# A change to a kernel

A Trainium2 kernel in Tile. Each change is traced through the code before it is run; then its result is given, and at the end why.

## The inputs

From the reference program:

~~~python
kernel_name = 'mk_recurrent_d1_jaxref_r4_6f8e87'
~~~

The reference program's inputs, by name, type and shape:

~~~text
L0_attn_x: float32 [4, 512, 512]
L0_attn_w_qkv: float32 [512, 1536]
L0_attn_w_out: float32 [512, 512]
L0_attn_q_gamma: float32 [32]
L0_attn_k_gamma: float32 [32]
L0_ffn_wq_gate: int32 [1408, 512]
L0_ffn_s_gate: float32 [1408]
L0_ffn_wq_up: int32 [1408, 512]
L0_ffn_s_up: float32 [1408]
L0_ffn_wq_down: int32 [512, 1408]
L0_ffn_s_down: float32 [512]
~~~

## The kernel

This version passes the check below.

~~~python
from contextlib import ExitStack
import numpy as np
import concourse.bass as bass
import concourse.tile as tile
from concourse import mybir
from concourse.bass import ts
from concourse.masks import make_identity
from concourse._compat import with_exitstack
F32 = mybir.dt.float32
F32R = mybir.dt.float32r
U32 = mybir.dt.uint32
I32 = mybir.dt.int32
AF = mybir.ActivationFunctionType
ALU = mybir.AluOpType
AX = mybir.AxisListType
PSUM = bass.MemoryType.PSUM
P = 128
B, N, D = 4, 512, 512
NH, HD = 16, 32
HID = 1408
NT = N // P
NC = D // P
NF = HID // P
HPG = P // HD
LN_EPS = 1e-5
RMS_EPS = 1e-6
THETA = 10000.0
ZERO_POINT = 128.0
BIG = 1e30
EXACT_MAX = 4096.0
def rope_table():
    exponent = np.arange(0, HD, 2, dtype=np.float32) / np.float32(HD)
    inv_freq = np.float32(1.0) / np.float32(THETA) ** exponent
    freqs = np.arange(N, dtype=np.float32)[:, None] * inv_freq[None, :]
    emb = np.concatenate((freqs, freqs), axis=-1)
    sign = np.where(np.arange(HD) < HD // 2, -1.0, 1.0).astype(np.float32)
    k = np.stack((np.cos(emb), np.sin(emb) * sign), axis=1)
    q = k * np.float32(-1.0 / np.sqrt(HD))
    return np.ascontiguousarray(np.stack((q, k), axis=1).astype(np.float32))
@with_exitstack
def interleaved(
    ctx: ExitStack,
    tc: tile.TileContext,
    x: bass.AP,
    w_qkv: bass.AP,
    w_out: bass.AP,
    q_gamma: bass.AP,
    k_gamma: bass.AP,
    wq_gate: bass.AP,
    s_gate: bass.AP,
    wq_up: bass.AP,
    s_up: bass.AP,
    wq_down: bass.AP,
    s_down: bass.AP,
    rope: bass.AP,
    out: bass.AP,
    wide: bass.AP,
):
    nc = tc.nc
    xf = x.rearrange("b t d -> (b t) d")
    of = out.rearrange("b t d -> (b t) d")
    const = ctx.enter_context(tc.tile_pool(name="const", bufs=1))
    seq = ctx.enter_context(tc.tile_pool(name="seq", bufs=1))
    two = ctx.enter_context(tc.tile_pool(name="two", bufs=2))
    xp = ctx.enter_context(tc.tile_pool(name="xp", bufs=NT))
    pp = ctx.enter_context(tc.tile_pool(name="pp", bufs=6))
    ptp = ctx.enter_context(tc.tile_pool(name="ptp", bufs=4))
    qp = ctx.enter_context(tc.tile_pool(name="qp", bufs=NT))
    tp_ = ctx.enter_context(tc.tile_pool(name="tmp", bufs=3))
    wk = ctx.enter_context(tc.tile_pool(name="wk", bufs=3))
    small = ctx.enter_context(tc.tile_pool(name="small", bufs=4))
    ps_a = ctx.enter_context(tc.tile_pool(name="ps_a", bufs=4, space=PSUM))
    ps_t = ctx.enter_context(tc.tile_pool(name="ps_t", bufs=2, space=PSUM))
    ps_v = ctx.enter_context(tc.tile_pool(name="ps_v", bufs=1, space=PSUM))
    ps_d = ctx.enter_context(tc.tile_pool(name="ps_d", bufs=1, space=PSUM))
    ctx.enter_context(tc.manual_schedule())
    def work(name):
        return wk.tile([P, N], F32, tag="wk", name=name)
    def bank_a(name):
        return ps_a.tile([P, 512], F32, tag="a", name=name)
    def bank_t(name):
        return ps_t.tile([P, 512], F32, tag="t", name=name)
    def heads(a):
        return a.rearrange("p (h d) -> p h d", d=HD)
    def copy(scalar, dst, src):
        if scalar:
            nc.scalar.copy(dst, src)
        else:
            nc.vector.tensor_copy(dst, src)
    x_tiles = {}
    def load_x(b, t):
        xt = xp.tile([P, D], F32, tag="x", name=f"x_{b}_{t}")
        nc.sync.dma_start(xt, xf[ts(b * NT + t, P), :])
        x_tiles[b, t] = xt
    half = HD // 2
    first = NF - 3 * (NC - 1)
    chunks = [list(range(first))] + [list(range(first + 3 * g, first + 3 * g + 3)) for g in range(NC - 1)]
    FC = 3
    ident = const.tile([P, P], F32, name="ident")
    make_identity(nc, ident)
    for t in range(NT):
        load_x(0, t)
    gam = work("gam")[:, 0 : 4 * HD].rearrange("p (a c d) -> p a c d", a=2, c=2)
    for i, g in enumerate((q_gamma, k_gamma)):
        nc.scalar.dma_start(gam[:, i, 0, :], g.partition_broadcast(P))
    tab = const.tile([P, NT, 2, 2, HD], F32, name="tab")
    nc.scalar.dma_start(tab, rope.rearrange("(t p) a c d -> p t a c d", p=P))
    wqkv = const.tile([P, NC, 3, NC, P], F32, name="wqkv")
    def load_wqkv(groups):
        for c in range(NC):
            nc.sync.dma_start(
                wqkv[:, c, :, groups, :],
                w_qkv[ts(c, P), :].rearrange("p (i g d) -> p i g d", i=3, g=NC)[:, :, groups, :],
            )
    load_wqkv(slice(0, 1))
    mask = const.tile([P, N], F32, name="mask")
    nc.gpsimd.memset(mask, 0.0)
    nc.gpsimd.affine_select(
        out=mask,
        in_=mask,
        compare_op=ALU.is_ge,
        fill=BIG,
        base=N - P,
        pattern=[[-1, N]],
        channel_multiplier=1,
    )
    wout = const.tile([P, NC, D], F32, name="wout")
    wgT = const.tile([P, NC, HID], F32R, name="wgT")
    wuT = const.tile([P, NC, HID], F32R, name="wuT")
    wdT = const.tile([P, NF, D], F32R, name="wdT")
    scales = const.tile([P, 2 * NF], F32, name="scales")
    def load_scales():
        srow = work("srow")
        at = 0
        for s in (s_gate, s_up):
            n = s.shape[0] // P
            nc.sync.dma_start(srow[at : at + n, 0:P], s.rearrange("(c p) -> c p", p=P))
            at += n
        return srow, at
    sdown = const.tile([P, D], F32, name="sdown")
    def prepare_scales(srow, at):
        tp = bank_t("sps")
        nc.tensor.transpose(tp[:, 0:at], srow[0:at, 0:P], ident[0:at, 0:at])
        nc.vector.tensor_copy(scales, tp[:, 0:at])
    def prepare_table():
        for lo, hi in ((0, half), (half, 0)):
            nc.vector.tensor_copy(gam[:, :, 1, lo : lo + half], gam[:, :, 0, hi : hi + half])
        tab_f = tab.rearrange("p t a c d -> p t (a c d)")
        gam_f = gam.rearrange("p a c d -> p (a c d)")
        nc.vector.tensor_tensor(
            tab_f, tab_f, gam_f.unsqueeze(1).to_broadcast([P, NT, 4 * HD]), ALU.mult
        )
    def preparations():
        down = 0
        for fs in chunks:
            for f in fs:
                for name, src, dst in (("g", wq_gate, wgT), ("u", wq_up, wuT)):
                    yield src[ts(f, P), :], NC, dst[:, :, ts(f, P)], f"{name}_{f}"
            while down <= fs[-1]:
                n = min(4, NF - down)
                for m in range(NC):
                    yield (
                        wq_down[ts(m, P), down * P : (down + n) * P],
                        n,
                        wdT[:, down : down + n, ts(m, P)],
                        f"d_{m}_{down}",
                    )
                down += n
    todo = list(preparations())
    n_prep = len(todo)
    largest = const.tile([P, n_prep], F32, name="largest")
    loaded, ready = [], []
    def load_weights(pool=xp, tag="x"):
        if todo:
            src, k, dst, name = todo.pop(0)
            raw = pool.tile([P, N], F32, tag=tag, name=f"w_{name}")[:, : k * P]
            nc.sync.dma_start(raw.bitcast(U32), src.bitcast(U32))
            loaded.append((raw, k, dst, name))
    def convert_weights():
        raw, k, dst, name = loaded.pop(0)
        nc.scalar.copy(raw, raw.bitcast(U32))
        ready.append((raw, k, dst, name))
    prepared = [0]
    def turn_weights():
        raw, k, dst, name = ready.pop(0)
        tp = bank_t(f"wt_{name}")
        for c in range(k):
            nc.tensor.transpose(tp[:, ts(c, P)], raw[:, ts(c, P)], ident)
        i = prepared[0]
        prepared[0] += 1
        nc.vector.tensor_scalar(
            dst,
            tp[:, : k * P].rearrange("p (c r) -> p c r", r=P),
            -ZERO_POINT,
            None,
            ALU.add,
            ALU.max,
            accum_out=largest[:, i : i + 1],
        )
    def weights(n):
        for _ in range(n):
            if ready:
                turn_weights()
        while loaded and len(ready) < 2:
            convert_weights()
        while todo and len(ready) + len(loaded) < NT:
            load_weights()
    def find_wide():
        assert prepared[0] == n_prep
        row = small.tile([P, 1], F32, tag="row", name="largest_row")
        nc.vector.tensor_reduce(row, largest, AX.X, ALU.max)
        tp = bank_t("largest_t")
        nc.tensor.transpose(tp[0:1, 0:P], row, ident)
        nc.vector.tensor_reduce(row[0:1, :], tp[0:1, 0:P], AX.X, ALU.max)
        nc.vector.tensor_single_scalar(wide, row[0:1, :], EXACT_MAX, ALU.is_gt)
    qT = seq.tile([P, N], F32, name="qT")
    kT = seq.tile([P, N], F32, name="kT")
    oT = seq.tile([P, NC, N], F32, name="oT")
    xnT = seq.tile([P, NC, N], F32, name="xnT")
    xh = seq.tile([P, NC, N], F32R, name="xh")
    xl = seq.tile([P, NC, N], F32R, name="xl")
    acc = seq.tile([P, NT, D], F32, name="acc")
    h = seq.tile([P, FC, 2, N], F32R, name="h")
    minus_half = const.tile([P, 2 * HPG], F32, name="minus_half")
    nc.gpsimd.memset(minus_half, -0.5)
    def inverse_root(dst, a, eps):
        nc.gpsimd.tensor_scalar_add(dst, a, eps)
        nc.gpsimd.tensor_tensor(dst, dst, minus_half[:, : dst.shape[-1]], ALU.pow)
    class Norm:
        def __init__(self, b):
            self.b = b
            self.mv = small.tile([P, NT, 2], F32, tag="mv", name=f"mv_{b}")
            self.rstd = small.tile([P, NT], F32, tag="ln_rstd", name=f"ln_rstd_{b}")
        def stats(self, t):
            st = small.tile([P, nc.vector.BN_STATS_DIM], F32, tag="st", name=f"st_{self.b}_{t}")
            nc.vector.bn_stats(st, x_tiles[self.b, t])
            nc.vector.bn_aggr(self.mv[:, t, :], st)
        def roots(self, ts_):
            inverse_root(self.rstd[:, ts_], self.mv[:, ts_, 1], LN_EPS)
        def apply(self, t):
            xt = x_tiles[self.b, t]
            nc.vector.tensor_scalar(
                xt, xt, self.mv[:, t, 0:1], self.rstd[:, t : t + 1], ALU.subtract, ALU.mult
            )
        def turn(self, t):
            tp = bank_t(f"xnt_{self.b}_{t}")
            for c in range(NC):
                nc.tensor.transpose(tp[:, ts(c, P)], x_tiles[self.b, t][:, ts(c, P)], ident)
            tp3 = tp.rearrange("p (c r) -> p c r", r=P)
            cols = ts(t, P)
            nc.scalar.copy(xnT[:, :, cols], tp3)
            nc.scalar.copy(xh[:, :, cols], tp3)
        def low(self, t):
            cols = ts(t, P)
            nc.gpsimd.tensor_tensor(
                xl[:, :, cols], xnT[:, :, cols], xh[:, :, cols].bitcast(F32), ALU.subtract
            )
    class Projection:
        def __init__(self, b, g):
            self.b, self.g = b, g
            self.v = two.tile([P, NT, P], F32, tag="v", name=f"v_{b}_{g}")
            self.banks, self.qk = {}, {}
        def product(self, t):
            bank = bank_a(f"qkv_{self.b}_{self.g}_{t}")[:, : 3 * P]
            for c in range(NC):
                nc.tensor.matmul(
                    bank.rearrange("p (i d) -> p i d", i=3),
                    lhsT=xnT[:, c, ts(t, P)],
                    rhs=wqkv[:, c, :, self.g, :],
                    start=(c == 0),
                    stop=(c == NC - 1),
                )
            self.banks[t] = bank
        def rotate(self, t):
            bank = self.banks[t]
            name = f"{self.b}_{self.g}_{t}"
            sq = tp_.tile([P, 2 * P], F32, tag="tmp", name=f"sq_{name}")
            nc.scalar.activation(sq, bank[:, : 2 * P], AF.Square)
            nc.scalar.copy(self.v[:, t, :], bank[:, 2 * P :])
            qk = qp.tile([P, 2 * P], F32, tag="qk", name=f"qk_{name}")
            qs = tp_.tile([P, 2 * P], F32, tag="tmp", name=f"qs_{name}")
            def four(a):
                return a.rearrange("p (i h d) -> p i h d", i=2, d=HD)
            def table(k, cols):
                a = tab[:, t, :, k, cols]
                return a.unsqueeze(2).to_broadcast([P, 2, HPG, a.shape[-1]])
            bank4 = four(bank[:, : 2 * P])
            nc.vector.tensor_tensor(four(qk), bank4, table(0, slice(0, HD)), ALU.mult)
            for lo, hi in ((0, half), (half, 0)):
                lo, hi = slice(lo, lo + half), slice(hi, hi + half)
                nc.vector.tensor_tensor(
                    four(qs)[:, :, :, lo], bank4[:, :, :, hi], table(1, lo), ALU.mult
                )
            ss = small.tile([P, 2 * HPG], F32, tag="ss", name=f"ss_{name}")
            nc.vector.tensor_reduce(ss, heads(sq), AX.X, ALU.add)
            nc.gpsimd.tensor_tensor(qk, qk, qs, ALU.add)
            inverse_root(ss, ss, HD * RMS_EPS)
            nc.gpsimd.tensor_tensor(
                heads(qk), heads(qk), ss.unsqueeze(2).to_broadcast([P, 2 * HPG, HD]), ALU.mult
            )
            self.qk[t] = qk
        def turn(self):
            for i, dst in enumerate((qT, kT)):
                tp = bank_t(f"qkt{i}_{self.b}_{self.g}")
                for t in range(NT):
                    nc.tensor.transpose(tp[:, ts(t, P)], self.qk[t][:, ts(i, P)], ident)
                copy(i == 0, dst, tp)
    class Step:
        def __init__(self, b, g, t, v, sums, pv):
            self.b, self.g, self.t, self.v, self.sums, self.pv = b, g, t, v, sums, pv
            self.keys = (t + 1) * P
            self.id = f"{b}_{g}_{t}"
            self.per = min(HPG, N // self.keys)
            self.rooms, self.probs, self.turned = [], [], []
        def scores(self):
            self.banks = []
            for j in range(HPG):
                bank = bank_a(f"sc_{self.id}_{j}")
                rows = slice(j * HD, (j + 1) * HD)
                nc.tensor.matmul(
                    bank[:, : self.keys],
                    lhsT=qT[rows, ts(self.t, P)],
                    rhs=kT[rows, : self.keys],
                    start=True,
                    stop=True,
                )
                self.banks.append(bank)
            self.least = small.tile([P, HPG], F32, tag="least", name=f"least_{self.id}")
        def probabilities(self, *js):
            for j in js:
                i = j % self.per
                if i == 0:
                    self.rooms.append(pp.tile([P, N], F32, tag="pr", name=f"pr_{self.id}_{j}"))
                pr = self.rooms[-1][:, i * self.keys : (i + 1) * self.keys]
                least = self.least[:, j : j + 1]
                nc.vector.tensor_tensor_reduce(
                    out=pr,
                    in0=self.banks[j][:, : self.keys],
                    in1=mask[:, N - self.keys :],
                    scale=float(HD),
                    scalar=3.0e38,
                    op0=ALU.add,
                    op1=ALU.min,
                    accum_out=least,
                )
                nc.scalar.activation(
                    pr,
                    pr,
                    AF.Exp,
                    bias=least,
                    scale=-1.0,
                    accum_out=self.sums[:, self.t, j : j + 1],
                )
                self.probs.append(pr)
        def turn(self, n, scalar):
            tp = bank_t(f"pt_{self.id}_{n}")
            pT = ptp.tile([P, N], F32, tag="pT", name=f"pT_{self.id}_{n}")
            for i in range(self.per):
                for k in range(self.t + 1):
                    nc.tensor.transpose(
                        tp[:, ts(i * (self.t + 1) + k, P)],
                        self.probs[n * self.per + i][:, ts(k, P)],
                        ident,
                    )
            used = self.per * self.keys
            copy(scalar, pT[:, :used], tp[:, :used])
            self.turned += [pT[:, i * self.keys : (i + 1) * self.keys] for i in range(self.per)]
        def values(self):
            for k in range(self.t + 1):
                for j in range(HPG):
                    nc.tensor.matmul(
                        self.pv[j * HD : (j + 1) * HD, ts(self.t, P)],
                        lhsT=self.v[:, k, ts(j, HD)],
                        rhs=self.turned[j][:, ts(k, P)],
                        start=(k == 0),
                        stop=(k == self.t),
                    )
        def spread_sums(self):
            nc.vector.reciprocal(self.sums, self.sums)
            self.spread = work(f"spread_{self.id}")
            nc.gpsimd.tensor_copy(
                heads(self.spread),
                self.sums.rearrange("p t j -> p (t j)")
                .unsqueeze(2)
                .to_broadcast([P, NT * HPG, HD]),
            )
        def turn_sums(self):
            tp = bank_t(f"rt_{self.id}")
            for t in range(NT):
                nc.tensor.transpose(tp[:, ts(t, P)], self.spread[:, ts(t, P)], ident)
            self.rT = work(f"rT_{self.id}")
            nc.scalar.copy(self.rT, tp)
        def divide(self):
            nc.vector.tensor_tensor(oT[:, self.g, :], self.pv, self.rT, ALU.mult)
    def steps(b, g, v):
        sums = small.tile([P, NT, HPG], F32, tag="sums", name=f"sums_{b}_{g}")
        pv = ps_v.tile([P, N], F32, tag="pv", name=f"pv_{b}_{g}")
        return [Step(b, g, t, v, sums, pv) for t in range(NT)]
    def hidden(b, f, i):
        bank = bank_a(f"h{i}_{b}_{f}")
        w = (wgT, wuT)[i]
        for c in range(NC):
            for a in (xh, xl):
                nc.tensor.matmul(
                    bank,
                    lhsT=w[:, c, ts(f, P)],
                    rhs=a[:, c, :],
                    start=(c == 0 and a is xh),
                    stop=(c == NC - 1 and a is xl),
                )
        return bank
    def gate(b, f, bank):
        sil = work(f"sil_{b}_{f}")
        nc.scalar.activation(sil, bank, AF.Silu, scale=scales[:, f : f + 1])
        return sil
    def gated(sil, f, bank, to):
        up = scales[:, NF + f : NF + f + 1]
        nc.vector.scalar_tensor_tensor(sil, bank, up, sil, ALU.mult, ALU.mult)
        nc.scalar.copy(to[:, 0, :], sil)
        nc.gpsimd.tensor_tensor(to[:, 1, :], sil, to[:, 0, :].bitcast(F32), ALU.subtract)
    def contract(b, g, t):
        bank = ps_d.tile([P, D], F32, tag="dn", name=f"dn_{b}_{g}_{t}")
        fs = chunks[g]
        for i, f in enumerate(fs):
            for a in range(2):
                nc.tensor.matmul(
                    bank,
                    lhsT=h[:, i, a, ts(t, P)],
                    rhs=wdT[:, f, :],
                    start=(i == 0 and a == 0),
                    stop=(f == fs[-1] and a == 1),
                )
        def add():
            at = acc[:, t, :]
            if g == 0:
                nc.vector.tensor_copy(at, bank)
            else:
                nc.vector.tensor_tensor(at, bank, at, ALU.add)
            if g == NC - 1:
                nc.gpsimd.tensor_tensor(at, at, sdown, ALU.mult)
        return add
    class Result:
        def __init__(self, b):
            self.b, self.gates, self.x = b, [], {}
        def gate(self):
            for t in range(NT):
                o = xp.tile([P, D], F32, tag="x", name=f"o_{self.b}_{t}")
                nc.scalar.activation(o, acc[:, t, :], AF.Silu)
                self.gates.append(o)
        def load(self, t):
            self.x[t] = work(f"xr_{self.b}_{t}")
            nc.sync.dma_start(self.x[t], xf[ts(self.b * NT + t, P), :])
        def project(self, t):
            self.bank = bank_a(f"so_{self.b}_{t}")
            for g in range(NC):
                nc.tensor.matmul(
                    self.bank,
                    lhsT=oT[:, g, ts(t, P)],
                    rhs=wout[:, g, :],
                    start=(g == 0),
                    stop=(g == NC - 1),
                )
        def store(self, t):
            o = self.gates[t]
            nc.vector.tensor_tensor(o, self.bank, o, ALU.mult)
            nc.gpsimd.tensor_tensor(o, o, self.x[t], ALU.add)
            nc.sync.dma_start(of[ts(self.b * NT + t, P), :], o)
    def hidden_window(b, g, last, fresh, result):
        if result is not None:
            result.gate()
        def drain(i):
            if last is not None:
                last.turn(i, scalar=False)
                last.turn(i + 1, scalar=True)
        fills = [
            lambda: drain(0),
            lambda: drain(2),
            lambda: (last.spread_sums() if last is not None else None, fresh.turn()),
        ]
        for i, f in enumerate(chunks[g]):
            bank = hidden(b, f, 0)
            sil = gate(b, f, bank)
            if fills:
                fills.pop(0)()
            bank = hidden(b, f, 1)
            gated(sil, f, bank, h[:, i])
            if fills:
                fills.pop(0)()
            if b == 0:
                weights(2)
        if last is not None:
            last.turn_sums()
            last.values()
    def attention_window(b, g, last, s, fresh, norm, stats, result):
        def turned(t):
            if norm is not None:
                norm.turn(t)
                norm.low(t)
        def project(t):
            if fresh is not None:
                fresh.product(t)
        def rotate(t):
            if fresh is not None:
                fresh.rotate(t)
            if stats is not None:
                if t < 2:
                    stats.stats(2 * t)
                    stats.stats(2 * t + 1)
                else:
                    if t == 2:
                        stats.roots(slice(0, NT))
                    stats.apply(2 * t - 4)
                    stats.apply(2 * t - 3)
        def beside(t):
            if b == 0:
                weights(2)
            if result is not None:
                result.project(t)
                result.store(t)
        s[0].scores()
        s[0].probabilities(0, 1, 2, 3)
        add = contract(b, g, 0)
        turned(0)
        s[1].scores()
        add()
        s[1].probabilities(0, 1, 2, 3)
        if last is not None:
            last.divide()
        add = contract(b, g, 1)
        s[0].turn(0, scalar=False)
        project(0)
        add()
        s[0].values()
        rotate(0)
        turned(1)
        beside(0)
        add = contract(b, g, 2)
        s[2].scores()
        add()
        s[2].probabilities(0, 1, 2, 3)
        s[1].turn(0, scalar=True)
        s[1].turn(1, scalar=False)
        project(1)
        s[1].values()
        rotate(1)
        turned(2)
        beside(1)
        add = contract(b, g, 3)
        s[3].scores()
        add()
        s[3].probabilities(0, 1)
        s[2].turn(0, scalar=True)
        s[3].probabilities(2)
        s[2].turn(1, scalar=False)
        s[3].probabilities(3)
        project(2)
        s[2].turn(2, scalar=True)
        s[2].turn(3, scalar=False)
        rotate(2)
        turned(3)
        beside(2)
        project(3)
        s[2].values()
        rotate(3)
        beside(3)
    units = [(b, g) for b in range(B) for g in range(NC)]
    def prologue():
        norm, fresh = Norm(0), Projection(0, 0)
        for _ in range(6):
            load_weights(pp, "pr")
        scales_in = load_scales()
        load_wqkv(slice(1, NC))
        nc.sync.dma_start(sdown, s_down.partition_broadcast(P))
        for t in range(NT):
            norm.stats(t)
            norm.roots(slice(t, t + 1))
            if t:
                norm.apply(t - 1)
                norm.turn(t - 1)
        norm.apply(NT - 1)
        norm.turn(NT - 1)
        prepare_table()
        for t in range(NT):
            norm.low(t)
        fresh.product(0)
        fresh.rotate(0)
        convert_weights()
        convert_weights()
        for t in range(1, NT):
            fresh.product(t)
            weights(2)
            fresh.rotate(t)
        prepare_scales(*scales_in)
        return fresh
    fresh, last, norm = prologue(), None, None
    for u, (b, g) in enumerate(units):
        result = Result(b - 1) if g == 0 and b else None
        hidden_window(b, g, last, fresh, result)
        if result is not None:
            for t in range(NT):
                result.load(t)
        if (b, g) == (0, 1):
            nc.sync.dma_start(wout, w_out.rearrange("(c p) m -> p c m", p=P))
        stats = None
        if g == NC - 2 and b + 1 < B:
            if b == 0:
                find_wide()
            for t in range(NT):
                load_x(b + 1, t)
            stats = norm = Norm(b + 1)
        s = steps(b, g, fresh.v)
        fresh = Projection(*units[u + 1]) if u + 1 < len(units) else None
        attention_window(
            b, g, last, s, fresh, norm if g == NC - 1 and b + 1 < B else None, stats, result
        )
        last = s[3]
    result = Result(B - 1)
    result.gate()
    for n in range(HPG):
        last.turn(n, scalar=n % 2)
    last.spread_sums()
    last.turn_sums()
    last.values()
    last.divide()
    for t in range(NT):
        result.load(t)
    for t in range(NT):
        result.project(t)
        result.store(t)
@with_exitstack
def in_float32(
    ctx: ExitStack,
    tc: tile.TileContext,
    x: bass.AP,
    w_qkv: bass.AP,
    w_out: bass.AP,
    q_gamma: bass.AP,
    k_gamma: bass.AP,
    wq_gate: bass.AP,
    s_gate: bass.AP,
    wq_up: bass.AP,
    s_up: bass.AP,
    wq_down: bass.AP,
    s_down: bass.AP,
    rope: bass.AP,
    out: bass.AP,
):
    nc = tc.nc
    xf = x.rearrange("b t d -> (b t) d")
    of = out.rearrange("b t d -> (b t) d")
    const = ctx.enter_context(tc.tile_pool(name="const", bufs=1))
    xp = ctx.enter_context(tc.tile_pool(name="xp", bufs=2 * NT))
    xtp = ctx.enter_context(tc.tile_pool(name="xtp", bufs=1))
    seq = ctx.enter_context(tc.tile_pool(name="seq", bufs=4))
    pp = ctx.enter_context(tc.tile_pool(name="pp", bufs=6))
    ptp = ctx.enter_context(tc.tile_pool(name="ptp", bufs=6))
    wk = ctx.enter_context(tc.tile_pool(name="wk", bufs=8))
    small = ctx.enter_context(tc.tile_pool(name="small", bufs=4))
    ps_acc = ctx.enter_context(tc.tile_pool(name="ps_acc", bufs=4, space=PSUM))
    ps_mm = ctx.enter_context(tc.tile_pool(name="ps_mm", bufs=3, space=PSUM))
    ps_pv = ctx.enter_context(tc.tile_pool(name="ps_pv", bufs=1, space=PSUM))
    def work(name, dtype=F32):
        return wk.tile([P, N], dtype, tag="wk", name=name)
    def mm_bank(name):
        return ps_mm.tile([P, 512], F32, tag="mm", name=name)
    def acc_bank(name):
        return ps_acc.tile([P, 512], F32, tag="acc", name=name)
    copies = [0]
    def evacuate(dst, src):
        copies[0] += 1
        if copies[0] % 2:
            nc.vector.tensor_copy(dst, src)
        else:
            nc.scalar.copy(dst, src)
    def load_x(b):
        tiles = []
        for t in range(NT):
            xt = xp.tile([P, D], F32, tag="x", name=f"x_{b}_{t}")
            nc.sync.dma_start(xt, xf[ts(b * NT + t, P), :])
            tiles.append(xt)
        return tiles
    ident = const.tile([P, P], F32, name="ident")
    make_identity(nc, ident)
    x_next = load_x(0)
    wqkv = const.tile([P, NC, 3 * D], F32, name="wqkv")
    for c in range(NC):
        nc.sync.dma_start(wqkv[:, c, :], w_qkv[ts(c, P), :])
    mask = const.tile([P, N], F32, name="mask")
    nc.gpsimd.memset(mask, 0.0)
    nc.gpsimd.affine_select(
        out=mask,
        in_=mask,
        compare_op=ALU.is_ge,
        fill=BIG,
        base=N - P,
        pattern=[[-1, N]],
        channel_multiplier=1,
    )
    gam = const.tile([P, 2, 2, HD], F32, name="gam")
    half = HD // 2
    for i, g in enumerate((q_gamma, k_gamma)):
        nc.sync.dma_start(gam[:, i, 0, :], g.partition_broadcast(P))
        nc.sync.dma_start(gam[:, i, 1, 0:half], g[half:HD].partition_broadcast(P))
        nc.sync.dma_start(gam[:, i, 1, half:HD], g[0:half].partition_broadcast(P))
    tab = const.tile([P, NT, 2, 2, HD], F32, name="tab")
    nc.sync.dma_start(tab, rope.rearrange("(t p) a c d -> p t a c d", p=P))
    tab_f = tab.rearrange("p t a c d -> p t (a c d)")
    gam_f = gam.rearrange("p a c d -> p (a c d)")
    nc.vector.tensor_tensor(
        tab_f, tab_f, gam_f.unsqueeze(1).to_broadcast([P, NT, 4 * HD]), ALU.mult
    )
    wout = const.tile([P, NC, D], F32, name="wout")
    nc.sync.dma_start(wout, w_out.rearrange("(c p) m -> p c m", p=P))
    scales = const.tile([P, 2 * NF + NC], F32, name="scales")
    srow = work("srow")
    at = 0
    for s in (s_gate, s_up, s_down):
        n = s.shape[0] // P
        nc.sync.dma_start(srow[at : at + n, 0:P], s.rearrange("(c p) -> c p", p=P))
        at += n
    sps = mm_bank("sps")
    nc.tensor.transpose(sps[:, 0:at], srow[0:at, 0:P], ident[0:at, 0:at])
    nc.vector.tensor_copy(scales, sps[:, 0:at])
    wgT = const.tile([P, NC, HID], F32, name="wgT")
    wuT = const.tile([P, NC, HID], F32, name="wuT")
    wdT = const.tile([P, NF, D], F32, name="wdT")
    def prepare(src, scale, n, dst, name):
        raw = work(f"raw_{name}", I32)
        nc.sync.dma_start(raw[:, : n * P], src)
        wf = work(f"wf_{name}")
        nc.vector.tensor_scalar(
            wf[:, : n * P], raw[:, : n * P], -ZERO_POINT, scale, ALU.add, ALU.mult
        )
        tp = mm_bank(f"wt_{name}")
        for c in range(n):
            nc.tensor.transpose(tp[:, ts(c, P)], wf[:, ts(c, P)], ident)
        tp3 = tp[:, : n * P].rearrange("p (c r) -> p c r", r=P)
        evacuate(dst, tp3)
    def preparations():
        for i, (src, dst) in enumerate(((wq_gate, wgT), (wq_up, wuT))):
            for f in range(NF):
                col = i * NF + f
                yield (src[ts(f, P), :], scales[:, col : col + 1], NC, dst[:, :, ts(f, P)], f"{i}_{f}")
        for m in range(NC):
            for f in range(0, NF, 4):
                n = min(4, NF - f)
                col = 2 * NF + m
                yield (
                    wq_down[ts(m, P), f * P : (f + n) * P],
                    scales[:, col : col + 1],
                    n,
                    wdT[:, f : f + n, ts(m, P)],
                    f"2_{m}_{f}",
                )
    todo = list(preparations())
    def normalise(b, x_tiles):
        xnT = xtp.tile([P, NC, N], F32, tag="xnT", name=f"xnT_{b}")
        mv = small.tile([P, NT, 2], F32, tag="mv", name=f"mv_{b}")
        for t in range(NT):
            st = small.tile([P, nc.vector.BN_STATS_DIM], F32, tag="st", name=f"st_{b}_{t}")
            nc.vector.bn_stats(st, x_tiles[t])
            nc.vector.bn_aggr(mv[:, t, :], st)
        rstd = small.tile([P, NT], F32, tag="ln_rstd", name=f"ln_rstd_{b}")
        nc.vector.tensor_scalar_add(rstd, mv[:, :, 1], LN_EPS)
        nc.scalar.sqrt(rstd, rstd)
        nc.vector.reciprocal(rstd, rstd)
        for t in range(NT):
            xn = work(f"xn_{b}_{t}")
            nc.vector.tensor_scalar(
                xn, x_tiles[t], mv[:, t, 0:1], rstd[:, t : t + 1], ALU.subtract, ALU.mult
            )
            tp = mm_bank(f"xnt_{b}_{t}")
            for c in range(NC):
                nc.tensor.transpose(tp[:, ts(c, P)], xn[:, ts(c, P)], ident)
            tp3 = tp.rearrange("p (c r) -> p c r", r=P)
            evacuate(xnT[:, :, ts(t, P)], tp3)
        return xnT
    def project_qkv(b, xnT):
        qT = seq.tile([P, NC, N], F32, tag="seq", name=f"qT_{b}")
        kT = seq.tile([P, NC, N], F32, tag="seq", name=f"kT_{b}")
        v = seq.tile([P, NT, D], F32, tag="seq", name=f"v_{b}")
        def rotated(t):
            banks = []
            for i in range(3):
                bank = acc_bank(f"qk_{b}_{t}_{i}") if i < 2 else mm_bank(f"v_{b}_{t}")
                for c in range(NC):
                    nc.tensor.matmul(
                        bank,
                        lhsT=xnT[:, c, ts(t, P)],
                        rhs=wqkv[:, c, ts(i, D)],
                        start=(c == 0),
                        stop=(c == NC - 1),
                    )
                banks.append(bank)
            nc.scalar.copy(v[:, t, :], banks[2])
            ss = small.tile([P, 2, NH], F32, tag="ss", name=f"ss_{b}_{t}")
            for i in range(2):
                sq = work(f"sq_{b}_{t}_{i}")
                nc.scalar.activation(sq, banks[i], AF.Square)
                nc.vector.tensor_reduce(
                    ss[:, i, :], sq.rearrange("p (h d) -> p h d", d=HD), AX.X, ALU.add
                )
            nc.vector.tensor_scalar(ss, ss, 1.0 / HD, RMS_EPS, ALU.mult, ALU.add)
            nc.scalar.sqrt(ss, ss)
            nc.vector.reciprocal(ss, ss)
            res = []
            for i in range(2):
                qn = work(f"qn_{b}_{t}_{i}")
                qn3 = qn.rearrange("p (h d) -> p h d", d=HD)
                nc.vector.tensor_tensor(
                    qn3,
                    banks[i].rearrange("p (h d) -> p h d", d=HD),
                    ss[:, i, :].unsqueeze(2).to_broadcast([P, NH, HD]),
                    ALU.mult,
                )
                qc = work(f"qc_{b}_{t}_{i}")
                qc3 = qc.rearrange("p (h d) -> p h d", d=HD)
                cos = tab[:, t, i, 0, :].unsqueeze(1).to_broadcast([P, NH, HD])
                nc.gpsimd.tensor_tensor(qc3, qn3, cos, ALU.mult)
                qs = work(f"qs_{b}_{t}_{i}")
                qs3 = qs.rearrange("p (h d) -> p h d", d=HD)
                for lo, hi in ((0, half), (half, 0)):
                    sin = tab[:, t, i, 1, lo : lo + half].unsqueeze(1)
                    nc.vector.tensor_tensor(
                        qs3[:, :, lo : lo + half],
                        qn3[:, :, hi : hi + half],
                        sin.to_broadcast([P, NH, half]),
                        ALU.mult,
                    )
                nc.gpsimd.tensor_tensor(qc, qc, qs, ALU.add)
                res.append(qc)
            return res
        def turn(t, pair):
            for i, dst in enumerate((qT, kT)):
                tp = mm_bank(f"qkt_{b}_{t}_{i}")
                for g in range(NC):
                    nc.tensor.transpose(tp[:, ts(g, P)], pair[i][:, ts(g, P)], ident)
                evacuate(dst[:, :, ts(t, P)], tp.rearrange("p (g r) -> p g r", r=P))
        before = None
        for t in range(NT):
            pair = rotated(t)
            if before is not None:
                turn(*before)
            before = (t, pair)
        turn(*before)
        return qT, kT, v
    def attention(b, qT, kT, v, between):
        oT = seq.tile([P, NC, N], F32, tag="seq", name=f"oT_{b}")
        sums, pvs = {}, {}
        def scores(g, t):
            if t == 0:
                sums[g] = small.tile([P, NT, HPG], F32, tag="sums", name=f"sums_{b}_{g}")
            keys = (t + 1) * P
            banks = []
            for j in range(HPG):
                bank = acc_bank(f"sc_{b}_{g}_{t}_{j}")
                rows = slice(j * HD, (j + 1) * HD)
                nc.tensor.matmul(
                    bank[:, :keys],
                    lhsT=qT[rows, g, ts(t, P)],
                    rhs=kT[rows, g, :keys],
                    start=True,
                    stop=True,
                )
                banks.append(bank)
            least = small.tile([P, HPG], F32, tag="least", name=f"least_{b}_{g}_{t}")
            probs = []
            for j in range(HPG):
                pr = pp.tile([P, N], F32, tag="pr", name=f"pr_{b}_{g}_{t}_{j}")
                nc.vector.tensor_tensor_reduce(
                    out=pr[:, :keys],
                    in0=banks[j][:, :keys],
                    in1=mask[:, N - keys :],
                    scale=1.0,
                    scalar=3.0e38,
                    op0=ALU.add,
                    op1=ALU.min,
                    accum_out=least[:, j : j + 1],
                )
                nc.scalar.activation(
                    pr[:, :keys],
                    pr[:, :keys],
                    AF.Exp,
                    bias=least[:, j : j + 1],
                    scale=-1.0,
                    accum_out=sums[g][:, t, j : j + 1],
                )
                probs.append(pr)
            return probs
        def values(g, t, probs):
            if t == 0:
                pvs[g] = ps_pv.tile([P, N], F32, tag="pv", name=f"pv_{b}_{g}")
            keys = (t + 1) * P
            turned = []
            for j in range(HPG):
                tp = mm_bank(f"pt_{b}_{g}_{t}_{j}")
                for k in range(t + 1):
                    nc.tensor.transpose(tp[:, ts(k, P)], probs[j][:, ts(k, P)], ident)
                pT = ptp.tile([P, N], F32, tag="pT", name=f"pT_{b}_{g}_{t}_{j}")
                evacuate(pT[:, :keys], tp[:, :keys])
                turned.append(pT)
            for k in range(t + 1):
                for j in range(HPG):
                    head = g * HPG + j
                    nc.tensor.matmul(
                        pvs[g][j * HD : (j + 1) * HD, ts(t, P)],
                        lhsT=v[:, k, ts(head, HD)],
                        rhs=turned[j][:, ts(k, P)],
                        start=(k == 0),
                        stop=(k == t),
                    )
            if t == NT - 1:
                finish(g)
        def finish(g):
            nc.vector.reciprocal(sums[g], sums[g])
            spread = work(f"spread_{b}_{g}")
            nc.gpsimd.tensor_copy(
                spread.rearrange("p (s d) -> p s d", d=HD),
                sums[g].rearrange("p t j -> p (t j)").unsqueeze(2).to_broadcast([P, NT * HPG, HD]),
            )
            tp = mm_bank(f"rt_{b}_{g}")
            for t in range(NT):
                nc.tensor.transpose(tp[:, ts(t, P)], spread[:, ts(t, P)], ident)
            rT = work(f"rT_{b}_{g}")
            nc.scalar.copy(rT, tp)
            nc.vector.tensor_tensor(oT[:, g, :], pvs[g], rT, ALU.mult)
        before = None
        for g in range(NC):
            for t in range(NT):
                probs = scores(g, t)
                between()
                if before is not None:
                    values(*before)
                before = (g, t, probs)
        values(*before)
        return oT
    def project_out(b, oT):
        s = seq.tile([P, NT, D], F32, tag="seq", name=f"s_{b}")
        for t in range(NT):
            bank = mm_bank(f"so_{b}_{t}")
            for g in range(NC):
                nc.tensor.matmul(
                    bank,
                    lhsT=oT[:, g, ts(t, P)],
                    rhs=wout[:, g, :],
                    start=(g == 0),
                    stop=(g == NC - 1),
                )
            evacuate(s[:, t, :], bank)
        return s
    def ffn(b, xnT, s, x_tiles):
        down = [acc_bank(f"dn_{b}_{t}") for t in range(NT)]
        def hidden(f):
            banks = []
            for i, w in enumerate((wgT, wuT)):
                bank = mm_bank(f"h_{b}_{f}_{i}")
                for c in range(NC):
                    nc.tensor.matmul(
                        bank,
                        lhsT=w[:, c, ts(f, P)],
                        rhs=xnT[:, c, :],
                        start=(c == 0),
                        stop=(c == NC - 1),
                    )
                banks.append(bank)
            h = work(f"h_{b}_{f}")
            nc.scalar.activation(h, banks[0], AF.Silu)
            nc.vector.tensor_tensor(h, h, banks[1], ALU.mult)
            return h
        def contract(f, h):
            for t in range(NT):
                nc.tensor.matmul(
                    down[t],
                    lhsT=h[:, ts(t, P)],
                    rhs=wdT[:, f, :],
                    start=(f == 0),
                    stop=(f == NF - 1),
                )
        before = None
        for f in range(NF):
            h = hidden(f)
            if before is not None:
                contract(*before)
            before = (f, h)
        contract(*before)
        for t in range(NT):
            o = work(f"o_{b}_{t}")
            nc.scalar.activation(o, down[t], AF.Silu)
            nc.vector.tensor_tensor(o, o, s[:, t, :], ALU.mult)
            nc.gpsimd.tensor_tensor(o, o, x_tiles[t], ALU.add)
            nc.sync.dma_start(of[ts(b * NT + t, P), :], o)
    for b in range(B):
        x_tiles = x_next
        xnT = normalise(b, x_tiles)
        qT, kT, v = project_qkv(b, xnT)
        if b + 1 < B:
            x_next = load_x(b + 1)
        def between():
            for _ in range(3):
                if todo:
                    prepare(*todo.pop(0))
        oT = attention(b, qT, kT, v, between)
        s = project_out(b, oT)
        ffn(b, xnT, s, x_tiles)
def attn_times_ffn(tc: tile.TileContext, *args: bass.AP):
    nc = tc.nc
    with tc.tile_pool(name="flag", bufs=1) as flag:
        wide = flag.tile([1, 1], I32, name="wide")
        interleaved(tc, *args, wide=wide)
        over = nc.values_load(wide, min_val=0, max_val=1)
        with tc.If(over != 0):
            in_float32(tc, *args)
_INS = [
    "L0_attn_x",
    "L0_attn_w_qkv",
    "L0_attn_w_out",
    "L0_attn_q_gamma",
    "L0_attn_k_gamma",
    "L0_ffn_wq_gate",
    "L0_ffn_s_gate",
    "L0_ffn_wq_up",
    "L0_ffn_s_up",
    "L0_ffn_wq_down",
    "L0_ffn_s_down",
]
def kernel(**inputs):
    import concourse.bacc as bacc
    from concourse.bass_utils import run_bass_kernel_spmd
    nc = bacc.Bacc("TRN2", target_bir_lowering=False, num_devices=1)
    given = {name: np.ascontiguousarray(inputs[name]) for name in _INS}
    given["rope"] = rope_table()
    arrays, args = {}, []
    for name, a in given.items():
        arrays[f"in_{name}"] = a
        args.append(
            nc.dram_tensor(f"in_{name}", a.shape, mybir.dt.from_np(a.dtype), kind="ExternalInput").ap()
        )
    args.append(nc.dram_tensor("out_0", (B, N, D), F32, kind="ExternalOutput").ap())
    with tile.TileContext(nc) as tc:
        attn_times_ffn(tc, *args)
    r = run_bass_kernel_spmd(nc, [arrays], core_ids=[0])
    return r.results[0]["out_0"]
~~~

## The check

Each version is built for the chip and then run in the instruction-level simulator with its race detector on. The run must end, and the outputs must be finite and agree with the reference within bounds. A version can fail by a data race, a semaphore race, a deadlock, NaN or inf, wrong values, a read of memory that it has not written, or a refusal by the build. The simulator fills memory that was never written with NaN and refuses most reads of bytes that still belong to an earlier tile. Tile gives a tile its slot at its first write; tiles of one tag take their slots in the order in which the code first writes them, while other ready work may be reordered; a deadlock over slots is found when the kernel is built.

## Change 1, to the kernel above

~~~diff
--- before.py
+++ after.py
@@ -441,31 +441,35 @@
         return add
     class Result:
         def __init__(self, b):
-            self.b, self.gates, self.x = b, [], {}
+            self.b, self.gates, self.banks, self.x = b, [], {}, {}
         def gate(self):
             for t in range(NT):
                 o = xp.tile([P, D], F32, tag="x", name=f"o_{self.b}_{t}")
                 nc.scalar.activation(o, acc[:, t, :], AF.Silu)
                 self.gates.append(o)
         def load(self, t):
-            self.x[t] = work(f"xr_{self.b}_{t}")
+            self.x[t] = xnT[:, t, :] if self.b == B - 1 else work(f"xr_{self.b}_{t}")
             nc.sync.dma_start(self.x[t], xf[ts(self.b * NT + t, P), :])
-        def project(self, t):
-            self.bank = bank_a(f"so_{self.b}_{t}")
-            for g in range(NC):
+        def project(self, t, groups=range(NC)):
+            if groups[0] == 0:
+                self.banks[t] = bank_a(f"so_{self.b}_{t}")
+            for g in groups:
                 nc.tensor.matmul(
-                    self.bank,
+                    self.banks[t],
                     lhsT=oT[:, g, ts(t, P)],
                     rhs=wout[:, g, :],
                     start=(g == 0),
                     stop=(g == NC - 1),
                 )
-        def store(self, t):
+        def store(self, t, cut=False):
             o = self.gates[t]
-            nc.vector.tensor_tensor(o, self.bank, o, ALU.mult)
-            nc.gpsimd.tensor_tensor(o, o, self.x[t], ALU.add)
+            for i, cols in enumerate((slice(0, D // 2), slice(D // 2, D)) if cut else (slice(0, D),)):
+                a = o[:, cols]
+                nc.vector.tensor_tensor(a, self.banks[t][:, cols], a, ALU.mult)
+                engine = nc.vector if i else nc.gpsimd
+                engine.tensor_tensor(a, a, self.x[t][:, cols], ALU.add)
             nc.sync.dma_start(of[ts(self.b * NT + t, P), :], o)
-    def hidden_window(b, g, last, fresh, result):
+    def hidden_window(b, g, last, fresh, result, beside):
         if result is not None:
             result.gate()
         def drain(i):
@@ -486,31 +490,22 @@
             gated(sil, f, bank, h[:, i])
             if fills:
                 fills.pop(0)()
+            for e in beside[i]:
+                e()
             if b == 0:
                 weights(2)
         if last is not None:
             last.turn_sums()
             last.values()
-    def attention_window(b, g, last, s, fresh, norm, stats, result):
+    def attention_window(b, g, last, s, fresh, norm, result):
         def turned(t):
             if norm is not None:
                 norm.turn(t)
                 norm.low(t)
         def project(t):
-            if fresh is not None:
-                fresh.product(t)
+            fresh.product(t)
         def rotate(t):
-            if fresh is not None:
-                fresh.rotate(t)
-            if stats is not None:
-                if t < 2:
-                    stats.stats(2 * t)
-                    stats.stats(2 * t + 1)
-                else:
-                    if t == 2:
-                        stats.roots(slice(0, NT))
-                    stats.apply(2 * t - 4)
-                    stats.apply(2 * t - 3)
+            fresh.rotate(t)
         def beside(t):
             if b == 0:
                 weights(2)
@@ -563,6 +558,54 @@
         s[2].values()
         rotate(3)
         beside(3)
+    def last_window(b, g, last, s, result):
+        s[0].scores()
+        s[0].probabilities(0, 1, 2, 3)
+        add = contract(b, g, 0)
+        s[1].scores()
+        add()
+        s[1].probabilities(0, 1, 2, 3)
+        last.divide()
+        add = contract(b, g, 1)
+        s[0].turn(0, scalar=False)
+        s[2].scores()
+        s[2].probabilities(0)
+        add()
+        s[2].probabilities(1, 2, 3)
+        s[0].values()
+        add = contract(b, g, 2)
+        s[1].turn(0, scalar=False)
+        s[1].turn(1, scalar=False)
+        s[3].scores()
+        s[3].probabilities(0)
+        add()
+        s[3].probabilities(1)
+        s[1].values()
+        add = contract(b, g, 3)
+        s[2].turn(0, scalar=False)
+        s[3].probabilities(2)
+        s[2].turn(1, scalar=False)
+        s[3].probabilities(3)
+        s[2].turn(2, scalar=False)
+        s[2].turn(3, scalar=False)
+        add()
+        s[3].spread_sums()
+        result.project(0, range(NC - 1))
+        s[2].values()
+        s[3].turn(0, scalar=False)
+        result.project(1, range(NC - 1))
+        s[3].turn(1, scalar=False)
+        result.project(2, range(NC - 1))
+        s[3].turn(2, scalar=False)
+        s[3].turn(3, scalar=True)
+        s[3].turn_sums()
+        result.project(3, range(NC - 1))
+        s[3].values()
+        s[3].divide()
+        result.gate()
+        for t in range(NT):
+            result.project(t, range(NC - 1, NC))
+            result.store(t, cut=t == NT - 1)
     units = [(b, g) for b in range(B) for g in range(NC)]
     def prologue():
         norm, fresh = Norm(0), Projection(0, 0)
@@ -595,38 +638,37 @@
     fresh, last, norm = prologue(), None, None
     for u, (b, g) in enumerate(units):
         result = Result(b - 1) if g == 0 and b else None
-        hidden_window(b, g, last, fresh, result)
+        beside = [[], [], []]
+        if g == NC - 2 and b + 1 < B:
+            for t in range(NT):
+                load_x(b + 1, t)
+            norm = Norm(b + 1)
+            beside[1] += [lambda t=t: norm.stats(t) for t in (0, 1)]
+            beside[2] += [lambda t=t: norm.stats(t) for t in (2, 3)]
+            beside[2].append(lambda: norm.roots(slice(0, NT)))
+        if g == NC - 1 and b + 1 < B:
+            for i, tiles in enumerate(((0,), (1, 2), (3,))):
+                beside[i] += [lambda t=t: norm.apply(t) for t in tiles]
+        hidden_window(b, g, last, fresh, result, beside)
         if result is not None:
             for t in range(NT):
                 result.load(t)
         if (b, g) == (0, 1):
             nc.sync.dma_start(wout, w_out.rearrange("(c p) m -> p c m", p=P))
-        stats = None
-        if g == NC - 2 and b + 1 < B:
-            if b == 0:
-                find_wide()
-            for t in range(NT):
-                load_x(b + 1, t)
-            stats = norm = Norm(b + 1)
+        if (b, g) == (0, NC - 2):
+            find_wide()
         s = steps(b, g, fresh.v)
-        fresh = Projection(*units[u + 1]) if u + 1 < len(units) else None
+        if u + 1 == len(units):
+            break
+        fresh = Projection(*units[u + 1])
         attention_window(
-            b, g, last, s, fresh, norm if g == NC - 1 and b + 1 < B else None, stats, result
+            b, g, last, s, fresh, norm if g == NC - 1 and b + 1 < B else None, result
         )
         last = s[3]
     result = Result(B - 1)
-    result.gate()
-    for n in range(HPG):
-        last.turn(n, scalar=n % 2)
-    last.spread_sums()
-    last.turn_sums()
-    last.values()
-    last.divide()
     for t in range(NT):
         result.load(t)
-    for t in range(NT):
-        result.project(t)
-        result.store(t)
+    last_window(b, g, last, s, result)
 @with_exitstack
 def in_float32(
     ctx: ExitStack,
~~~

### Trace

1. Hunks in order.
 - `Result`: `self.bank` becomes the dict `self.banks`. `project` takes `groups`. `store` takes `cut`. `load` uses `xnT[:, t, :]` for the last batch instead of a `wk` tile.
 - `hidden_window`: runs `beside[i]` before `weights(2)`.
 - `attention_window`: loses `stats` and the None guards on `fresh`.
 - `last_window`: new, with tags `a`, `t`, `pv`, `dn`, `pr`, `pT`, `wk`, `x`, `least`, `sums`.
 - Main loop: `load_x(b + 1, t)` moves ahead of `hidden_window` at g=2. Stats and roots run in that hidden window, applies in the g=3 one. `find_wide` stays after the window. The last unit breaks out to `last_window`.

2. Early `load_x` at (0,2). The `x` tag has 4 slots and also carries raw weights. Do the x loads block on weights that never drain?
 - `n_prep`: 22 gate/up pieces. Down pieces come 4 at chunk 0 (f 0..3), 4 at chunk 1 (f 4..7), none at chunk 2 and 4 at chunk 3. The total is 34.
 - Turned: 6 in the prologue, 4 in hidden (0,0) (10), 8 beside attention (18), 6 in hidden (0,1) (24), 8 in attention (32).
 - At the start of unit (0,2) two pieces are in `ready`, already loaded and converted, and `todo` is empty.
 - `x_1_0` and `x_1_1` get free slots. `x_1_2` and `x_1_3` wait for the last two raw tiles.
 - Those are read by PE transposes in `weights(2)` at i=0. They need no later DMA. `norm.stats(2)` stands in `beside[2]`, after that call. The DVE and PE therefore reach the release before anything needs `x_1_2`. The sync queue only holds the loads meanwhile, so no cycle forms.

3. `find_wide` asserts `prepared[0] == n_prep`. Hidden (0,2) turns the last 2, giving 34, and the call follows it.

4. For b=1 and 2 at g=2: the `o` tiles of batch b-1 took the four `x` slots in unit (b,0) and were stored there by `result.store(t)`. The new loads wait only for those output DMAs, which are earlier on the sync queue.

5. Closures. `lambda t=t: norm.stats(t)` binds t, and `norm` is reassigned to `Norm(b + 1)` before the lists are built and run. `beside` has 3 entries; chunks have 2, 3, 3, 3 elements, and the filled lists belong to g=2 and g=3 only, so index 2 is always executed. Order: stats 0,1, then 2,3, then `roots(slice(0, NT))`. In the next unit apply runs 0; 1,2; 3. `norm.turn(0)` comes in the attention window after that. Every `mv` and `rstd` column is written before its read. `apply` alters x tiles, while hidden (b,3) reads `xh` and `xl`, so no operand is disturbed.

6. Removed guards: `attention_window` is reached only when `u + 1 < len(units)`, so `fresh` is never None. At the last unit `steps(b, g, fresh.v)` uses `Projection(3,3)`, whose v was filled in attention (3,2). `last` is then s[3] of (3,2), and hidden (3,3) turned it, spread its sums and ran its values. `last.divide()` in `last_window` completes `oT[:, 2, :]`.

7. Using `xnT` as x storage. Slice `[:, t, :]` is [128, 512] F32 and equals the x row block. Who still reads `xnT`? `fresh.product` for (3,3) ran in attention (3,2), and `low` for batch 3 in attention (2,3). Hidden (3,3) reads only `xh` and `xl`. The DMA is a tracked write after those reads, and no later code writes `xnT`.

8. `pr` slots (6) in `last_window`. s[0] takes 1 and s[1] takes 2. `s[0].turn(0)` frees 1, leaving 2. s[2] takes 4, making 6. Both `s[1].turn` calls free 2, leaving 4. s[3] takes 2, making 6. `s[2].turn(0)` precedes `probabilities(2)`, and `s[2].turn(1)` precedes `probabilities(3)`. The count never exceeds 6.

9. `pT` slots (4): s[0] uses 1 and its values follow. s[1] uses 2, then values. s[2] uses 4, and `s[2].values()` stands before `s[3].turn(0)`. s[3] uses 4, then values. Turn counts 1, 2, 4, 4 match `per` = 4, 2, 1, 1.

10. PSUM.
 - Tag `a` (4): each `scores()` follows all four probabilities of the previous step. After `s[3].probabilities(3)` the four `so` banks are opened by projects 0..3 and nothing else asks for tag `a`.
 - Tag `dn` (1): contracts 0, 1, 2, 3 each have their `add()` before the next contract.
 - Tag `pv` (1): the new one is first written in `s[0].values()`, after `last.divide()`.
 - Tag `t` (2): every bank is copied out in the same helper that fills it.

11. Split accumulation. `project(t, range(NC - 1))` runs g=0,1,2 with start at g=0. `range(3, 4)` has `groups[0]` = 3, so it allocates nothing and accumulates with stop. Could another start clear the bits? The Trainium skill's PSUM page says that `first_mm` clears the whole bank over the written quadrants. Each `so` tile fills its own bank, and the transposes and `values` between target other banks. The sum survives. In `pv`, a new t clears bits but keeps finished columns, and concurrent j groups sit in different quadrants.

12. Sources of that product: `oT[:, 0..2, :]` are complete after step 6. `oT[:, 3, :]` comes from `s[3].divide()`, before the g=3 matmuls. `s[3].spread_sums()` follows all s[3] probabilities, so the 16 sums exist. `turn_sums` precedes `divide`. `wk` holds spread and rT, 2 of 3 slots.

13. `result.gate()` runs after the fourth `add()`, so `acc` carries all chunks times `sdown`. The o tiles take x slots, free since batch 2 was stored and batch 3 was turned.

14. `store(3, cut=True)`: columns 0..255 are multiplied on DVE and added on GpSimd; 256..511 do both on DVE. GpSimd operands `a` and `x` are SBUF. DVE has one PSUM input in the multiply and two SBUF inputs starting at partition 0 in the add. The DMA reads both halves after tracked writes.

15. Uncut stores for batches 0..2 use the same loop with `slice(0, D)`. Default `groups` starts at 0 and allocates `banks[t]`. `result.load` there still takes four `wk` tiles out of three slots; the fourth waits for the GpSimd add of store 0, which needs no later sync DMA.

16. Weighing: no fault was found. The riskiest new access is the early load of `x_1_2` into a slot held by a raw weight tile; `weights(2)` at i=0, ahead of `beside[2]`, closes it. Next is the split `so` accumulation, closed by its separate banks. The forecast is that the version builds and gives right values.

Verdict before the run: it passes the check (chance of passing: 90 in 100).

### Result

The version passed the check. It also gave the right result on a Trainium2 chip.

## Why change 1 passed

A near version deadlocked:

~~~text
DeadlockException: Deadlock detected!
Tile xr_3_3_6831 (needed by I-6832, InstDMACopy from kernel.py::452) is waiting for a slot of tag 'wk' of pool 'wk' (bufs=3); all of that tag's slots are held by xr_3_0_6825, xr_3_1_6827, xr_3_2_6829.
If the tiles on a line above must be live at the same time, raise bufs= for their tag or give some of them another tag.
  line 1081, in kernel: with tile.TileContext(nc) as tc:
~~~

From that version to this one:

~~~diff
--- before.py
+++ after.py
@@ -449,5 +449,5 @@
                 self.gates.append(o)
         def load(self, t):
-            self.x[t] = work(f"xr_{self.b}_{t}")
+            self.x[t] = xnT[:, t, :] if self.b == B - 1 else work(f"xr_{self.b}_{t}")
             nc.sync.dma_start(self.x[t], xf[ts(self.b * NT + t, P), :])
         def project(self, t, groups=range(NC)):
~~~

The easiest place to break is the tail. Change 1 moves the batch 3 `result.load(t)` calls ahead of `last_window`, but `s[3].spread_sums()` and `s[3].turn_sums()` inside it still take `wk` tiles through `work(...)`. Pool `wk` has `bufs=3`. With `work(f"xr_{self.b}_{t}")`, xr_3_0, xr_3_1 and xr_3_2 fill it and xr_3_3 asks for a fourth slot.

The first release is the add of `self.x[t]` in `store`. Its input needs the g=3 product, hence `s[3].divide()`, hence `spread` and `rT`. Those come after xr_3_3 in the tag's order, so the wait closes on itself. The message gives the tag, the three holders and the waiter. The rest of the circle is read from the code.

`self.x[t] = xnT[:, t, :] if self.b == B - 1` takes these loads out of the tag. The borrowed bytes are free: batch 3's last `xnT` reader is `fresh.product` for unit (3,3), written in attention (3,2), and no later code uses `xnT` for anything else. The old kernel loaded after `last.divide()`, which protected it. For batches 0 to 2, `spread` and `rT` are taken in `hidden_window`, before the loads, and `attention_window` takes no `wk` tile, so store 0 can free a slot.

The trace in hindsight. Step 7 did the deciding work on the bytes: it found the last readers of `xnT` and showed that the slices match in shape. It did not ask why the loads had to leave `wk`. Step 12 counted `spread` and `rT` as 2 of 3 slots, and step 15 saw four `xr` tiles against three slots, but neither joined them at the tail. There, a `wk` load would precede the tiles that its own release needs. Step 16 therefore ranked the early `x_1_2` load and the split accumulation as the riskiest places and left out the slot order. The result settles both of those doubts, in the simulator and in a correct chip run. No step rested on left-out lines.

To carry over. When loads are moved ahead of a computation whose result their consumers need, list every tile of the same tag first written in between, and check that a slot is released without waiting for any of them.
